# A change to a kernel

A Trainium2 kernel in raw Bass. Each change is traced through the code before it is run; then its result is given, and at the end why.

## The inputs

From the reference program:

~~~python
kernel_name = 'mk_adj_resnorm_d4_adj_r2_e2d566'
~~~

The reference program's inputs, by name, type and shape:

~~~text
x: float32 [4096, 128]
adj: float32 [4096, 4096]
L0_gnn_W_in: float32 [128, 128]
L0_gnn_W_out: float32 [128, 128]
L1_gnn_t: float32 [1]
L1_gnn_alpha: float32 [1]
L1_gnn_W: float32 [128, 128]
L1_gnn_b: float32 [128]
L2_gnn_W0: float32 [3, 128, 128]
L2_gnn_b0: float32 [128]
L2_gnn_W1: float32 [3, 128, 128]
L2_gnn_b1: float32 [128]
L3_gnn_beta1: float32 [1]
L3_gnn_beta2: float32 [1]
~~~

## The kernel

This version passes the check below. Parts that the changes do not touch are left out, as marked.

~~~python
import concourse.bass as bass
from concourse import mybir
from contextlib import ExitStack
def build_gnn_stack(nc, x, adj, w_in, w_out, alpha, w1t, b1, w2a, b2a, w2b, b2b, beta1, beta2, out):
    fp32 = mybir.dt.float32
    fp32r = mybir.dt.float32r
    ALU = mybir.AluOpType
    ACT = mybir.ActivationFunctionType
    AX = mybir.AxisListType
    P = 128
    N, D = x.shape
    NT = N // P
    Q = 32
    NA = P // Q
    RANGE = N // NA
    CH = 512
    NCH = N // CH
    TPC = CH // P
    GR = CH // Q
    NQ = 4
    QC = RANGE // NQ
    NU = 2 * NQ
    SETS = QC // Q // 2
    FR = 4
    TR = 4
    OC = N // 2
    OT = 2
    NO = NT // OT
    EPS = 1e-5
    NEG = -1e9
    LEAK = 0.3
    NORM_MIN2 = 1e-24
    KINDS = ["in", "l1", "cheb1", "cheb2", "cheb1", "cheb2f"]
    AGG_DVE = [1, 3, 5]
    X_PASSES = [0, 1, 3, 5]
    LN_PASSES = [0, 1, 5]
    ELU_PASSES = [3, 5]
    FOLD_PASSES = [0, 1, 2, 3, 4]
    def nth(passes, p, k):
        return NCH * passes.index(p) + k
    ctx = ExitStack()
    with ctx:
        def sb(name, shape, dt=fp32):
            return ctx.enter_context(nc.sbuf_tensor(name, shape, dt))
        def sem(name):
            return ctx.enter_context(nc.semaphore(name))
        sc = sb("sc", [P, 3])
        ident = sb("ident", [P, P])
# ... lines 49 to 56 left out
        with ExitStack() as passes_ctx:
            def sb_a(name, shape, dt=fp32):
                return passes_ctx.enter_context(nc.sbuf_tensor(name, shape, dt))
# ... lines 60 to 84 left out
        PT2 = 2 * P
        pt_h = sb("pt_h", [P, NT, PT2], fp32r)
        pt_l = sb("pt_l", [P, NT, PT2], fp32r)
        k_h = sb("k_h", [P, N], fp32r)
        k_l = sb("k_l", [P, N], fp32r)
        v_h = sb("v_h", [P, NT, D], fp32r)
        v_l = sb("v_l", [P, NT, D], fp32r)
        o_s = sb("o_s", [P, PT2])
# ... lines 93 to 95 left out
        hk = sb("hk", [P, PT2])
# ... lines 97 to 104 left out
        x3_d = nc.dram_tensor("x3_d", [N, D], fp32, kind="Internal").ap()
        h_d = nc.dram_tensor("h_d", [N, D], fp32, kind="Internal").ap()
        hk_d = nc.dram_tensor("hk_d", [P, N], fp32, kind="Internal").ap()
        psum = ctx.enter_context(nc.psum_tensor("psum", [P, 8, CH], fp32))
# ... lines 109 to 148 left out
        max_ready = sem("max_ready")
        exp_done = sem("exp_done")
        tp_done = sem("tp_done")
        ev_high = sem("ev_high")
        ev_low = sem("ev_low")
        k_high = sem("k_high")
        k_split = sem("k_split")
        v_high = sem("v_high")
        v_split = sem("v_split")
        q_raw = sem("q_raw")
        q_made = sem("q_made")
        qh_ready = sem("qh_ready")
        ql_ready = sem("ql_ready")
        pv_done = sem("pv_done")
        o_staged = sem("o_staged")
        ot_ready = sem("ot_ready")
        h_done = sem("h_done")
        h_ready = sem("h_ready")
        hs_ready = sem("hs_ready")
        hss_ready = sem("hss_ready")
# ... lines 169 to 172 left out
        hx_ready = sem("hx_ready")
        hk_ready = sem("hk_ready")
        hk_stored = sem("hk_stored")
        hk_free = sem("hk_free")
        x3_stored = sem("x3_stored")
# ... lines 178 to 182 left out
        def pairs(eng, body):
            body(0, 0)
            body(1, 1)
            with eng.Fori(1, NCH // 2) as m:
                body(m * 2, 0)
                body(m * 2 + 1, 1)
        def before(passes, p, k):
            whole = NCH * len([q for q in passes if q < p])
            return whole + k if p in passes else whole
        def wait_apart(eng, semaphore, value):
            eng.wait_ge(semaphore, value)
            eng.sem_inc(carried, 1)
        def wait_some(eng, semaphore, value):
            if not (isinstance(value, int) and value <= 0):
                eng.wait_ge(semaphore, value)
        def attention(eng, step):
            for tt in range(4):
                step(0, tt, True, tt >= 2, False)
            with eng.Fori(1, NT // 4 - 1) as g:
                for tt in range(4):
                    step(g, tt, True, True, tt % 2 == 0)
            for tt in range(4):
                step(NT // 4 - 1, tt, True, True, tt % 2 == 0)
            step(NT // 4, 0, False, True, True)
            step(NT // 4, 1, False, True, False)
            step(NT // 4, 2, False, False, True)
        def next_tile(g, tt):
            return (g, tt + 1) if tt < 3 else (g + 1, 0)
        def pt_cut(w, tt):
            return (slice(None), slice(4 * w, 4 * w + 4), slice(tt % 2 * P, (tt % 2 + 1) * P))
        def row(ap):
            return ap.rearrange("p a d -> p (a d)")
        class Steps:
            def __init__(self, eng, semaphore, base):
                self.eng, self.semaphore, self.base, self.n = eng, semaphore, base, 0
            def inc(self, instruction):
                instruction.then_inc(self.semaphore, 1)
                self.n += 1
            def wait(self):
                self.eng.wait_ge(self.semaphore, self.base + self.n)
        block = ctx.enter_context(nc.Block())
        @block.sync
        def _(sp):
            for sweep in range(2):
                for n in range(NO):
# ... lines 228 to 230 left out
                    src = adj[n * OT * P:(n + 1) * OT * P, sweep * OC:(sweep + 1) * OC]
                    sp.dma_start(ring[:, n % FR, :].rearrange("p (t c) -> p t c", t=OT),
                                 src.rearrange("(t p) c -> p t c", p=P)).then_inc(loaded[n % FR], 16)
            sp.wait_ge(o_pe, 2 * NO + FR)
            sp.wait_ge(o_act, OT * (2 * NO + FR))
            sp.wait_ge(o_dve, 2 * NO + FR)
            for p in range(6):
                with sp.Fori(0, NCH) as k:
                    for h in range(NQ):
                        wait_apart(sp, transposed, k * (2 * NQ) + (2 * NQ * NCH * p + 2 * h + 2))
                        for a in range(NA):
# ... lines 242 to 244 left out
                            sp.dma_start(dst, src.rearrange("(g q) c -> q g c", q=Q)).then_inc(loaded[h], 16)
            sp.wait_ge(transposed, 2 * NQ * NCH * 6 + 2 * FR)
            for layer in range(2):
                if layer == 1:
                    sp.wait_ge(pv_done, NT // 2)
                    sp.wait_ge(hk_stored, 16 * (NT // 2))
                    sp.dma_start(xt[:, :], hk_d).then_inc(h_loaded[0], 16)
                    sp.wait_ge(h_stored, 16 * (NT // 2))
                    sp.dma_start(xn[:, :, :], h_d.rearrange("(t p) d -> p t d", p=P)).then_inc(h_loaded[1], 16)
                with sp.Fori(0, NT // 4) as g:
                    for tt in range(4):
                        wait_apart(sp, tp_done, g * 32 + (8 * NT * layer + 8 * tt + 8))
                        sp.dma_start(ring[:, tt, :], adj[bass.ds(g * 4 * P + tt * P, P), :])\
                          .then_inc(loaded[tt], 16)
        N_CONSTS = 11
        LOADS_O = 2 * NO // FR * 16
        LOADS_P = LOADS_O + 6 * NCH * NA * 16
        @block.tensor
        def _(pe):
            pe.sem_inc(o_pe, FR)
            pe.sem_inc(mm_done, TR)
            pe.sem_inc(y_ready, 1)
# ... lines 267 to 272 left out
            with pe.Fori(0, 2) as sweep:
                pe.wait_ge(o_res, sweep + 1)
                for n in range(NO):
                    pe.wait_ge(loaded[n % FR], sweep * (LOADS_O // 2) + 16 * (n // FR + 1))
                    tile = ring[:, n % FR, :].rearrange("p (t c) -> p t c", t=OT)
                    for t in range(OT):
# ... lines 279 to 292 left out
            for p in range(6):
# ... lines 294 to 296 left out
                def multiply(k, parity, u):
                    pe.wait_ge(transposed, NU * NCH * p + k * NU + u + 1 + 2 * FR)
                    for s in range(SETS):
                        b = u * SETS + s
                        last = nc.tensor.matmul(psum[:, parity, :], xf[:, p % 2, b, :], tring[:, u % TR, s, :],
                                                start=(b == 0), stop=(b == NT - 1))
                    last.then_inc(mm_done, 1)
                def rows(k):
# ... lines 305 to 308 left out
                    for t in range(TPC):
                        o = psum[:, 2, t * D:(t + 1) * D]
                        cut = slice(t * P, (t + 1) * P)
                        if kind == "in":
                            last = nc.tensor.matmul(o, agg_s[:, cut], w_in_s[:, :], start=True, stop=True)
                        elif kind == "l1":
                            last = nc.tensor.matmul(o, agg_s[:, cut], w1_s[:, :], start=True, stop=True)
                        elif kind == "cheb1":
                            last = nc.tensor.transpose(o, agg_s[:, cut], ident[:, :])
                        else:
                            w = w2_s[:, (p - 3) // 2]
                            nc.tensor.matmul(o, st0[:, cut], w[:, 0, :], start=True, stop=False)
                            nc.tensor.matmul(o, st1[:, cut], w[:, 1, :], start=False, stop=False)
                            last = nc.tensor.matmul(o, agg_s[:, cut], w[:, 2, :], start=False, stop=True)
                    last.then_inc(y_ready, 1)
                def columns(k):
                    if p not in X_PASSES:
                        return
                    src = ys
                    if p == 5:
                        src = ns
                        pe.wait_ge(ns_ready, k + 1)
                    else:
                        pe.wait_ge(ys_ready, NCH * p + k + 1)
                    pe.wait_ge(xt_done, before(X_PASSES, p, k) + 1)
                    for t in range(TPC):
                        last = nc.tensor.transpose(psum[:, 3, t * P:(t + 1) * P], src[:, t, :], ident[:, :])
                    last.then_inc(x_ready, 1)
                def chunk(k, parity):
                    first = isinstance(k, int) and k == 0
                    for u in range(NU):
                        multiply(k, parity, u)
                        if u == 1 and not first:
                            rows(k - 1)
                    if not first:
                        columns(k - 1)
                pairs(pe, chunk)
                rows(NCH - 1)
                columns(NCH - 1)
            for layer in range(2):
                R0 = NT * layer
                G0 = NT // 2 * layer
                pe.wait_ge(k_split, 4 * (layer + 1))
                def step(g, tt, scores, back, pending):
                    if scores:
                        pe.wait_ge(ql_ready, g * 4 + (R0 + tt + 1))
                    for q in range(4):
                        if scores:
                            pe.wait_ge(s_masked, g * 16 + (4 * (R0 + tt) + q + 1))
                            slot = tt % 2
                            for weights, parts in ((q_h, (k_h, k_l)), (q_l, (k_h,))):
                                for c in range(2):
                                    j = (2 * q + c) * CH
                                    for part in parts:
                                        last = nc.tensor.matmul(psum[:, 2 * (q % 2) + c, :], weights[:, slot, :],
                                                                part[:, j:j + CH],
                                                                start=(weights is q_h and part is k_h),
                                                                stop=(weights is q_l), skip_group_check=True)
                            last.then_inc(s_ready, 1)
                        if q == 0 and pending:
                            G = g * 2 + (tt // 2 - 2)
                            pe.wait_ge(o_staged, G + (G0 + 1))
                            if layer == 0:
                                pe.wait_ge(hk_ready, G + 1)
                            else:
                                pe.wait_ge(h_ready, G + G0)
                            for t in range(2):
                                last = nc.tensor.transpose(psum[:, 7, t * P:(t + 1) * P],
                                                           o_s[:, t * P:(t + 1) * P], ident[:, :])
                            last.then_inc(ot_ready, 1)
                        if back:
                            if q == 0:
                                pe.wait_ge(exp_done, g * 4 + (R0 + tt - 1))
                            for w in (2 * q, 2 * q + 1):
                                pe.wait_ge(ev_low, g * 32 + (8 * (R0 + tt - 2) + w + 1))
                                for i in range(4):
                                    u = 4 * w + i
                                    last = nc.tensor.transpose(psum[:, 4 + w % 2, i * P:(i + 1) * P],
                                                               ring[:, (tt - 2) % 4, u * P:(u + 1) * P], ident[:, :])
                                last.then_inc(tp_done, 1)
                    if pending and layer == 0:
                        pe.wait_ge(hns_ready, g * 2 + (tt // 2 - 1))
                        for t in range(2):
                            last = nc.tensor.transpose(psum[:, 7, PT2 + t * P:PT2 + (t + 1) * P],
                                                       hz[:, t, :], ident[:, :])
                        last.then_inc(hx_ready, 1)
                    if back and tt % 2:
                        pe.wait_ge(ev_low, g * 32 + (8 * (R0 + tt - 1) + 2))
                        pe.wait_ge(v_split, 2 * (layer + 1))
                        for u in range(NT):
                            for v, probs in ((v_h, pt_h), (v_h, pt_l), (v_l, pt_h)):
                                last = nc.tensor.matmul(psum[:, 6, 0:PT2], v[:, u, :], probs[:, u, :],
                                                        start=(u == 0 and v is v_h and probs is pt_h),
                                                        stop=(u == NT - 1 and v is v_l))
                        last.then_inc(pv_done, 1)
                attention(pe, step)
        SWEEP_STEPS = NO * OT + 4
        POST_STEPS = {"in": 2, "l1": 3, "cheb1": 0, "cheb2": 1, "cheb2f": 6}
        H_STEPS = (2, 5)
        @block.vector
        def _(ve):
            ve.sem_inc(o_dve, FR)
            ve.sem_inc(o_res, 1)
            ve.sem_inc(transposed, 2 * FR)
            ve.sem_inc(y_used, 1)
            ve.sem_inc(s_masked, 2)
            ve.sem_inc(ev_low, 2)
            ve.wait_ge(x_in, 16 * (1 + NA))
            ve.wait_ge(consts, 16 * N_CONSTS)
            deg_c = psum[:, 4, 0:NT // 2]
            with ve.Fori(0, 2) as sweep:
                steps = Steps(ve, dve_step, sweep * SWEEP_STEPS)
                acc = psum[:, 4:8, :].rearrange("p b c -> p (b c)")
                for n in range(NO):
                    ve.wait_ge(loaded[n % FR], sweep * (LOADS_O // 2) + 16 * (n // FR + 1))
                    tile = ring[:, n % FR, :].rearrange("p (t c) -> p t c", t=OT)
                    for t in range(OT):
                        if n + t == 0:
                            ins = nc.vector.tensor_copy(acc, tile[:, t, :])
                        else:
                            steps.wait()
                            ins = nc.vector.tensor_tensor(acc, acc, tile[:, t, :], ALU.add)
# ... lines 431 to 450 left out
            steps = Steps(ve, dve_step, 2 * SWEEP_STEPS)
            ve.wait_ge(o_act, OT * (2 * NO + FR))
            ve.wait_ge(o_res, 3)
            deg = rowp[:, 0, :]
# ... lines 455 to 477 left out
            def moments(steps, src, tiles):
                for t in range(tiles):
                    last = nc.vector.bn_stats(stats[:, t, :], src[:, t, :])
                steps.inc(last)
                wait_apart(ve, steps.semaphore, steps.base + steps.n)
                for t in range(tiles):
                    last = nc.vector.bn_aggr(mv[:, t, :], stats[:, t, :])
                steps.inc(last)
                steps.wait()
                nc.vector.tensor_scalar(var_s[:, 0:tiles], mv[:, 0:tiles, 1], EPS, None, ALU.add).then_inc(var_ready, 1)
# ... lines 488 to 490 left out
                def transpose(k, u):
                    if u % 2 == 0:
                        ve.wait_ge(loaded[u // 2], LOADS_O + 16 * NA * (NCH * p + 1) + k * (16 * NA))
                    ve.wait_ge(mm_done, NU * NCH * p + k * NU + u + 1)
                    src = ring[:, u // 2, :].rearrange("p (g b q) -> p g b q", g=GR, q=Q)
                    src = src[:, :, u % 2 * SETS:(u % 2 + 1) * SETS, :]
                    dst = tring[:, u % TR].rearrange("p b (g q) -> p g b q", q=Q)
                    nc.vector.transpose(dst, src).then_inc(transposed, 1)
# ... lines 499 to 513 left out
                def ys_free(k):
                    wait_some(ve, xn_copied, before(LN_PASSES, p, k))
                    wait_some(ve, folded, before(FOLD_PASSES, p, k) * (16 * NA))
                    wait_some(ve, x_ready, before(X_PASSES, p, k))
                    if p == 5:
                        wait_some(ve, x3_stored, k * 16)
                def layernorm(k, p_index, src):
                    ve.wait_ge(rstd_ready, k + (p_index + 1))
                    for t in range(TPC):
                        last = nc.vector.tensor_scalar(ys[:, t, :], src[:, t, :], mv[:, t, 0:1], rstd[:, t:t + 1],
                                                       ALU.subtract, ALU.mult)
                    last.then_inc(ys_ready, 1)
# ... lines 526 to 609 left out
                def chunk(k, parity):
                    first = isinstance(k, int) and k == 0
                    for u in range(NU):
                        transpose(k, u)
                        if u == 1 and not first:
                            aggregate(k - 1, 1 - parity)
                        if 3 <= u <= 6 and not first:
                            epilogue(k - 1, u - 3)
# ... lines 618 to 626 left out
            for layer in range(2):
                R0 = NT * layer
                G0 = NT // 2 * layer
                def mask(g, tt):
                    ve.wait_ge(loaded[tt], LOADS_P + 16 * (NT // 4 * layer + 1) + g * 16)
                    nc.vector.tensor_scalar(ring[:, tt, :], ring[:, tt, :], 0.0, NEG, ALU.is_le, ALU.mult)\
                      .then_inc(masked, 1)
                def query_low(g, tt):
                    ve.wait_ge(qh_ready, g * 4 + (R0 + tt + 1))
                    nc.vector.tensor_tensor(q_l[:, tt % 2, :], q_f[:, 1, :], q_h[:, tt % 2, :].bitcast(fp32),
                                            ALU.subtract).then_inc(ql_ready, 1)
                def values_low(part):
                    ve.wait_ge(v_high, 2 * layer + part + 1)
                    half = slice(part * (NT // 2), (part + 1) * (NT // 2))
                    nc.vector.tensor_tensor(v_l[:, half, :], xn[:, half, :], v_h[:, half, :].bitcast(fp32),
                                            ALU.subtract).then_inc(v_split, 1)
                def finish(g, tt):
                    G = g * 2 + (tt // 2 - 2)
                    steps = Steps(ve, h_done, G * H_STEPS[layer] + h_base)
                    ve.wait_ge(ot_ready, G + (G0 + 2))
                    steps.inc(nc.vector.reciprocal(rsum[:, :], esum[:, bass.ds(G * 2, 2)]))
                    steps.wait()
                    for t in range(2):
                        last = nc.vector.tensor_scalar(hr[:, t, :], psum[:, 7, t * D:(t + 1) * D],
                                                       rsum[:, t:t + 1], None, ALU.mult)
                    last.then_inc(h_ready, 1)
                    ve.wait_ge(h_ready, G + (G0 + 1))
                    if layer == 0:
                        ve.wait_ge(hy_free, G + 1)
                        nc.vector.scalar_tensor_tensor(hy[:, :, :], hr[:, :, :], LEAK, hr[:, :, :],
                                                       ALU.mult, ALU.max).then_inc(hs_ready, 1)
                        ve.wait_ge(hs_ready, G + 1)
                        for t in range(2):
                            last = nc.vector.tensor_tensor_reduce(out=hr[:, t, :], in0=hy[:, t, :], in1=hy[:, t, :],
                                                                  scale=1.0, scalar=0.0, op0=ALU.mult, op1=ALU.add,
                                                                  accum_out=ss[:, t:t + 1])
                        steps.inc(last)
                        steps.wait()
                        nc.vector.tensor_scalar(ss[:, 0:2], ss[:, 0:2], NORM_MIN2, None, ALU.max)\
                          .then_inc(hss_ready, 1)
                        ve.wait_ge(hrn_ready, G + 1)
                        for t in range(2):
                            last = nc.vector.tensor_scalar(hz[:, t, :], hy[:, t, :], rn[:, t:t + 1], None, ALU.mult)
                        last.then_inc(hns_ready, 1)
                    else:
                        steps.inc(nc.vector.scalar_tensor_tensor(hy[:, :, :], hr[:, :, :], LEAK, hr[:, :, :],
                                                                 ALU.mult, ALU.max))
                        steps.wait()
                        ve.wait_ge(x3_loaded, G * 16 + 16)
                        steps.inc(nc.vector.tensor_tensor(hy[:, :, :], hy[:, :, :], x3_s[:, :, :], ALU.add))
                        steps.wait()
                        moments(steps, hy, 2)
                        ve.wait_ge(rstd_ready, G + (3 * NCH + 1))
                        ve.wait_ge(out_free, G + 1)
                        for t in range(2):
                            last = nc.vector.tensor_scalar(hz[:, t, :], hy[:, t, :], mv[:, t, 0:1], rstd[:, t:t + 1],
                                                           ALU.subtract, ALU.mult)
                        last.then_inc(out_ready, 1)
                    assert steps.n == H_STEPS[layer], steps.n
                def step(g, tt, scores, back, pending):
                    last_tile = isinstance(g, int) and g * 4 + tt == NT - 1
                    if scores:
                        ve.wait_ge(masked, g * 4 + (R0 + tt + 1))
                    for q in range(4):
                        if scores:
                            wait_apart(ve, s_ready, g * 16 + (4 * (R0 + tt) + q + 1))
                            b = 2 * (q % 2)
                            part = ring[:, tt, q * 2 * CH:(q + 1) * 2 * CH]
                            nc.vector.tensor_tensor_reduce(
                                out=part, in0=psum[:, b:b + 2, :].rearrange("p b c -> p (b c)"), in1=part,
                                scale=1.0, scalar=-3e38, op0=ALU.add, op1=ALU.max,
                                accum_out=mx[:, tt % 2, q:q + 1]).then_inc(s_masked, 1)
                        if back:
                            for w in (2 * q, 2 * q + 1):
                                ve.wait_ge(ev_high, g * 32 + (8 * (R0 + tt - 2) + w + 1))
                                cut = pt_cut(w, tt)
                                nc.vector.tensor_tensor(pt_l[cut], psum[:, 4 + w % 2, :].rearrange(
                                    "p (u i) -> p u i", i=P), pt_h[cut].bitcast(fp32), ALU.subtract)\
                                  .then_inc(ev_low, 1)
                        if q == 0 and scores and not last_tile:
                            query_low(*next_tile(g, tt))
                        if pending and q == 1:
                            finish(g, tt)
                    if scores:
                        ve.wait_ge(s_masked, g * 16 + (4 * (R0 + tt) + 6))
                        nc.vector.tensor_reduce(out=nmx[:, tt:tt + 1], in_=mx[:, tt % 2, :], axis=AX.X, op=ALU.max,
                                                negate=True).then_inc(max_ready, 1)
                        if not last_tile:
                            mask(*next_tile(g, tt))
                    if isinstance(g, int) and g == 0 and tt < 2:
                        values_low(tt)
                for part in range(4):
                    cut = slice(part * (N // 4), (part + 1) * (N // 4))
                    ve.wait_ge(k_high, 4 * layer + part + 1)
                    nc.vector.tensor_tensor(k_l[:, cut], xt[:, cut], k_h[:, cut].bitcast(fp32), ALU.subtract)\
                      .then_inc(k_split, 1)
                query_low(0, 0)
                mask(0, 0)
                attention(ve, step)
                h_base += NT // 2 * H_STEPS[layer]
        @block.scalar
        def _(act):
            act.sem_inc(o_act, OT * FR)
            act.sem_inc(xt_done, 1)
            act.sem_inc(hk_ready, 1)
            act.dma_start(xn[:, :, :], x.rearrange("(t p) d -> p t d", p=P)).then_inc(x_in, 16)
            for a in range(NA):
# ... lines 734 to 746 left out
            with act.Fori(0, 2) as sweep:
                for n in range(NO):
                    act.wait_ge(loaded[n % FR], sweep * (LOADS_O // 2) + 16 * (n // FR + 1))
                    tile = ring[:, n % FR, :].rearrange("p (t c) -> p t c", t=OT)
                    for t in range(OT):
                        act.wait_ge(o_act, sweep * (OT * NO) + (OT * (FR + n) + t))
                        nc.scalar.activation(junk, tile[:, t, :], ACT.Copy,
                                             accum_out=rowp[:, bass.ds(sweep, 1), n * OT + t:n * OT + t + 1]
                                             .rearrange("p a b -> p (a b)")).then_inc(o_act, 1)
                act.wait_ge(o_mm, sweep + 1)
                act.wait_ge(o_pe, sweep * NO + (NO + FR))
                nc.scalar.activation(out_s, psum[:, 0:4, :].rearrange("p b c -> p (b c)"), ACT.Copy)\
                  .then_inc(o_copied, 1)
                act.wait_ge(o_dve, sweep * NO + (NO + FR))
                nc.scalar.activation(col_s, psum[:, 4:8, :].rearrange("p b c -> p (b c)"), ACT.Copy)\
                  .then_inc(o_copied, 1)
            act.wait_ge(consts, 16 * N_CONSTS)
            for p in range(6):
                kind = KINDS[p]
                def stage(k, parity):
                    cut = bass.ds(k * CH, CH)
                    act.wait_ge(y_ready, k + (NCH * p + 1))
                    if kind in ("cheb2", "cheb2f"):
                        act.wait_ge(xt_done, before(X_PASSES, p, 0) + 1)
                        nc.scalar.activation(st0[:, :], xt[:, cut], ACT.Copy)
                        act.wait_ge(agg_act, NCH * p)
                        nc.scalar.activation(st1[:, :], t1t[:, cut], ACT.Copy).then_inc(agg_act, 1)
                        return
                    act.wait_ge(mm_done, k * NU + (NU * (NCH * p + 1) + TR))
# ... lines 776 to 778 left out
                    elif kind == "in":
                        nc.scalar.activation(agg_s[:, :], psum[:, parity, :], ACT.Copy).then_inc(agg_act, 1)
                    else:
                        wait_some(act, agg_act, NCH * p)
                        nc.scalar.activation(t1t[:, cut], psum[:, parity, :], ACT.Copy)
                        nc.scalar.activation(agg_s[:, :], psum[:, parity, :], ACT.Copy).then_inc(agg_act, 1)
                def elu(k):
                    if p in ELU_PASSES:
                        act.wait_ge(elu_in, k + (before(ELU_PASSES, p, 0) + 1))
                        nc.scalar.activation(ns[:, :, :], ns[:, :, :], ACT.Exp).then_inc(elu_out, 1)
                def columns(k):
                    if p in X_PASSES:
                        wait_apart(act, x_ready, k + (before(X_PASSES, p, 0) + 1))
                        nc.scalar.activation(xt[:, bass.ds(k * CH, CH)], psum[:, 3, :], ACT.Copy).then_inc(xt_done, 1)
                def chunk(k, parity):
                    stage(k, parity)
                    if not (isinstance(k, int) and k == 0):
                        columns(k - 1)
                    elu(k)
# ... lines 798 to 800 left out
            act.wait_ge(xn_copied, 3 * NCH)
            for layer in range(2):
                R0 = NT * layer
                G0 = NT // 2 * layer
                if layer == 1:
                    act.wait_ge(h_loaded[0], 16)
                for part in range(4):
                    cut = slice(part * (N // 4), (part + 1) * (N // 4))
                    nc.scalar.activation(k_h[:, cut], xt[:, cut], ACT.Copy).then_inc(k_high, 1)
                def query_high(g, tt):
                    act.wait_ge(q_made, g * 4 + (R0 + tt + 1))
                    nc.scalar.activation(q_h[:, tt % 2, :], q_f[:, 1, :], ACT.Copy).then_inc(qh_ready, 1)
                def step(g, tt, scores, back, pending):
                    last_tile = isinstance(g, int) and g * 4 + tt == NT - 1
                    G = g * 2 + (tt // 2 - 2)
                    if scores and not last_tile:
                        query_high(*next_tile(g, tt))
                    if pending:
                        act.wait_ge(pv_done, G + (G0 + 1))
                        act.wait_ge(ot_ready, G + (G0 + 1))
                        nc.scalar.activation(o_s[:, :], psum[:, 6, 0:PT2], ACT.Copy).then_inc(o_staged, 1)
                    if back:
                        if isinstance(g, int) and g == 0 and tt == 2:
                            act.wait_ge(v_split, 2 * (layer + 1))
                        for w in range(8):
                            act.wait_ge(tp_done, g * 32 + (8 * (R0 + tt - 2) + w + 1 + 8 * FR))
                            nc.scalar.activation(pt_h[pt_cut(w, tt)], psum[:, 4 + w % 2, :].rearrange(
                                "p (u i) -> p u i", i=P), ACT.Copy).then_inc(ev_high, 1)
                    if pending and layer == 0:
                        act.wait_ge(hk_free, G + 1)
                        act.wait_ge(hx_ready, G + 1)
                        nc.scalar.activation(hk[:, :], psum[:, 7, PT2:2 * PT2], ACT.Copy).then_inc(hk_ready, 1)
                    if scores:
                        act.wait_ge(max_ready, g * 4 + (R0 + tt + 1))
                        nc.scalar.activation(ring[:, tt, :], ring[:, tt, :], ACT.Exp, bias=nmx[:, tt:tt + 1],
                                             accum_out=esum[:, bass.ds(g * 4 + tt, 1)]).then_inc(exp_done, 1)
                query_high(0, 0)
                if layer == 1:
                    act.wait_ge(h_loaded[1], 16)
                for part in range(2):
                    half = slice(part * (NT // 2), (part + 1) * (NT // 2))
                    nc.scalar.activation(v_h[:, half, :], xn[:, half, :], ACT.Copy).then_inc(v_high, 1)
                attention(act, step)
        @block.gpsimd
        def _(pool):
            nc.gpsimd.memset(ones[:, :], 1.0).then_inc(ident_ready, 1)
            nc.gpsimd.memset(mhalf[:, :], -0.5).then_inc(ident_ready, 1)
            nc.gpsimd.memset(ident[:, :], 0.0).then_inc(ident_ready, 1)
            pool.wait_ge(ident_ready, 3)
            nc.gpsimd.affine_select(out=ident[:, :], in_=ident[:, :], compare_op=ALU.not_equal, fill=1.0,
                                    base=0, pattern=[[-1, P]], channel_multiplier=1).then_inc(ident_ready, 1)
            pool.sem_inc(hy_free, 1)
# ... lines 853 to 877 left out
            for layer in range(2):
                R0 = NT * layer
                def query(g, tt):
                    if not (layer == 0 and isinstance(g, int) and g * 4 + tt == 0):
                        pool.wait_ge(ql_ready, g * 4 + (R0 + tt))
                    cut = bass.ds(g * (4 * P) + tt * P, P)
                    nc.gpsimd.tensor_tensor(q_f[:, 0, :], k_h[:, cut].bitcast(fp32), k_l[:, cut].bitcast(fp32),
                                            ALU.add).then_inc(q_raw, 1)
                    wait_apart(pool, q_raw, g * 4 + (R0 + tt + 1))
                    nc.gpsimd.tensor_scalar(q_f[:, 1, :], q_f[:, 0, :], sc[:, 1 + layer:2 + layer], None, ALU.mult)\
                      .then_inc(q_made, 1)
                def x3_rows(G):
                    return bass.ds(G * PT2, PT2)
                def step(g, tt, scores, back, pending):
                    G = g * 2 + (tt // 2 - 2)
                    if scores and not (isinstance(g, int) and g * 4 + tt == NT - 1):
                        query(*next_tile(g, tt))
                    if pending and layer == 0:
                        wait_apart(pool, hs_ready, G + 1)
                        pool.dma_start(h_d[x3_rows(G), :].rearrange("(t p) d -> p t d", p=P), hy[:, :, :])\
                          .then_inc(h_stored, 16)
                        pool.wait_ge(hss_ready, G + 1)
                        nc.gpsimd.tensor_tensor(rn[:, 0:2], ss[:, 0:2], mhalf[:, 0:2], ALU.pow).then_inc(hrn_ready, 1)
                        pool.wait_ge(h_stored, G * 16 + 16)
                        pool.sem_inc(hy_free, 1)
                        wait_apart(pool, hk_ready, G + 2)
                        pool.dma_start(hk_d[:, x3_rows(G)], hk[:, :]).then_inc(hk_stored, 16)
                        pool.wait_ge(hk_stored, G * 16 + 16)
                        pool.sem_inc(hk_free, 1)
                    if pending and layer == 1:
                        pool.wait_ge(var_ready, G + (3 * NCH + 1))
                        nc.gpsimd.tensor_tensor(rstd[:, 0:2], var_s[:, 0:2], mhalf[:, 0:2], ALU.pow)\
                          .then_inc(rstd_ready, 1)
                        wait_apart(pool, out_ready, G + 1)
                        pool.dma_start(out[x3_rows(G), :].rearrange("(t p) d -> p t d", p=P), hz[:, :, :])\
                          .then_inc(out_done, 16)
                        if not (isinstance(g, int) and g * 2 + tt // 2 - 2 == NT // 2 - 1):
                            pool.dma_start(x3_s[:, :, :], x3_d[x3_rows(G + 1), :].rearrange("(t p) d -> p t d", p=P))\
                              .then_inc(x3_loaded, 16)
                        pool.wait_ge(out_done, G * 16 + 16)
                        pool.sem_inc(out_free, 1)
                pool.wait_ge(k_split, 4 * (layer + 1))
                if layer == 1:
                    pool.sem_inc(out_free, 1)
                    pool.dma_start(x3_s[:, :, :], x3_d[0:PT2, :].rearrange("(t p) d -> p t d", p=P))\
                      .then_inc(x3_loaded, 16)
                query(0, 0)
                attention(pool, step)
            pool.wait_ge(out_done, 16 * (NT // 2))
    return nc
_INS = ["x", "adj", "L0_gnn_W_in", "L0_gnn_W_out", "L1_gnn_alpha", "L1_gnn_W", "L1_gnn_b",
        "L2_gnn_W0", "L2_gnn_b0", "L2_gnn_W1", "L2_gnn_b1", "L3_gnn_beta1", "L3_gnn_beta2"]
def kernel(**inputs):
# ... lines 931 to 933 left out
    from concourse.bass_utils import run_bass_kernel_spmd
    nc = bacc.Bacc("TRN2", target_bir_lowering=False, num_devices=1)
    arrays, args = {}, []
    for name in _INS:
# ... lines 938 to 942 left out
        args.append(nc.dram_tensor(f"in_{name}_dram", a.shape, mybir.dt.from_np(a.dtype),
                                   kind="ExternalInput").ap())
    out = nc.dram_tensor("out_dram", (4096, 128), mybir.dt.float32, kind="ExternalOutput").ap()
# ... lines 946 to 949 left out
~~~

## The check

Each version is built for the chip and then run in the instruction-level simulator with its race detector on. The run must end, and the outputs must be finite and agree with the reference within bounds. A version can fail by a data race, a semaphore race, a deadlock, NaN or inf, wrong values, a read of memory that it has not written, or a refusal by the build. The simulator fills memory that was never written with NaN and refuses most reads of bytes that still belong to an earlier tile.

## Change 1, to the kernel above

~~~diff
--- before.py
+++ after.py
@@ -200,12 +200,11 @@
                 step(0, tt, True, tt >= 2, False)
             with eng.Fori(1, NT // 4 - 1) as g:
                 for tt in range(4):
-                    step(g, tt, True, True, tt % 2 == 0)
+                    step(g, tt, True, True, True)
             for tt in range(4):
-                step(NT // 4 - 1, tt, True, True, tt % 2 == 0)
-            step(NT // 4, 0, False, True, True)
-            step(NT // 4, 1, False, True, False)
-            step(NT // 4, 2, False, False, True)
+                step(NT // 4 - 1, tt, True, True, True)
+            for tt in range(4):
+                step(NT // 4, tt, False, tt < 2, True)
         def next_tile(g, tt):
             return (g, tt + 1) if tt < 3 else (g + 1, 0)
         def pt_cut(w, tt):
@@ -349,7 +348,15 @@
                 R0 = NT * layer
                 G0 = NT // 2 * layer
                 pe.wait_ge(k_split, 4 * (layer + 1))
-                def step(g, tt, scores, back, pending):
+                def product(block, last_of_all=False):
+                    for u in range(4 * block, 4 * block + 4):
+                        for v, probs in ((v_h, pt_h), (v_h, pt_l), (v_l, pt_h)):
+                            last = nc.tensor.matmul(psum[:, 6, 0:PT2], v[:, u, :], probs[:, u, :],
+                                                    start=(u == 0 and v is v_h and probs is pt_h),
+                                                    stop=(u == NT - 1 and v is v_l))
+                    if last_of_all:
+                        last.then_inc(pv_done, 1)
+                def step(g, tt, scores, back, ends):
                     if scores:
                         pe.wait_ge(ql_ready, g * 4 + (R0 + tt + 1))
                     for q in range(4):
@@ -365,42 +372,40 @@
                                                                 start=(weights is q_h and part is k_h),
                                                                 stop=(weights is q_l), skip_group_check=True)
                             last.then_inc(s_ready, 1)
-                        if q == 0 and pending:
-                            G = g * 2 + (tt // 2 - 2)
-                            pe.wait_ge(o_staged, G + (G0 + 1))
-                            if layer == 0:
-                                pe.wait_ge(hk_ready, G + 1)
-                            else:
-                                pe.wait_ge(h_ready, G + G0)
-                            for t in range(2):
-                                last = nc.tensor.transpose(psum[:, 7, t * P:(t + 1) * P],
-                                                           o_s[:, t * P:(t + 1) * P], ident[:, :])
-                            last.then_inc(ot_ready, 1)
-                        if back:
-                            if q == 0:
-                                pe.wait_ge(exp_done, g * 4 + (R0 + tt - 1))
-                            for w in (2 * q, 2 * q + 1):
+                        if back and q == 0:
+                            pe.wait_ge(exp_done, g * 4 + (R0 + tt - 1))
+                        for w in (2 * q, 2 * q + 1):
+                            if ends and tt % 2 == 0 and w < 4:
+                                product(w + 4, last_of_all=(w == 3))
+                            if back:
                                 pe.wait_ge(ev_low, g * 32 + (8 * (R0 + tt - 2) + w + 1))
                                 for i in range(4):
                                     u = 4 * w + i
                                     last = nc.tensor.transpose(psum[:, 4 + w % 2, i * P:(i + 1) * P],
                                                                ring[:, (tt - 2) % 4, u * P:(u + 1) * P], ident[:, :])
                                 last.then_inc(tp_done, 1)
-                    if pending and layer == 0:
+                            if back and tt % 2 and w >= 4:
+                                if w == 4:
+                                    pe.wait_ge(v_split, 2 * (layer + 1))
+                                pe.wait_ge(ev_low, g * 32 + (8 * (R0 + tt - 2) + w - 4 + 1 + 2))
+                                product(w - 4)
+                    if ends and tt % 2 == 0:
+                        G = g * 2 + (tt // 2 - 2)
+                        pe.wait_ge(o_staged, G + (G0 + 1))
+                        if layer == 0:
+                            pe.wait_ge(hk_ready, G + 1)
+                        else:
+                            pe.wait_ge(h_ready, G + G0)
+                        for t in range(2):
+                            last = nc.tensor.transpose(psum[:, 7, t * P:(t + 1) * P],
+                                                       o_s[:, t * P:(t + 1) * P], ident[:, :])
+                        last.then_inc(ot_ready, 1)
+                    if ends and tt % 2 and layer == 0:
                         pe.wait_ge(hns_ready, g * 2 + (tt // 2 - 1))
                         for t in range(2):
                             last = nc.tensor.transpose(psum[:, 7, PT2 + t * P:PT2 + (t + 1) * P],
                                                        hz[:, t, :], ident[:, :])
                         last.then_inc(hx_ready, 1)
-                    if back and tt % 2:
-                        pe.wait_ge(ev_low, g * 32 + (8 * (R0 + tt - 1) + 2))
-                        pe.wait_ge(v_split, 2 * (layer + 1))
-                        for u in range(NT):
-                            for v, probs in ((v_h, pt_h), (v_h, pt_l), (v_l, pt_h)):
-                                last = nc.tensor.matmul(psum[:, 6, 0:PT2], v[:, u, :], probs[:, u, :],
-                                                        start=(u == 0 and v is v_h and probs is pt_h),
-                                                        stop=(u == NT - 1 and v is v_l))
-                        last.then_inc(pv_done, 1)
                 attention(pe, step)
         SWEEP_STEPS = NO * OT + 4
         POST_STEPS = {"in": 2, "l1": 3, "cheb1": 0, "cheb2": 1, "cheb2f": 6}
@@ -683,7 +688,7 @@
                                                            ALU.subtract, ALU.mult)
                         last.then_inc(out_ready, 1)
                     assert steps.n == H_STEPS[layer], steps.n
-                def step(g, tt, scores, back, pending):
+                def step(g, tt, scores, back, ends):
                     last_tile = isinstance(g, int) and g * 4 + tt == NT - 1
                     if scores:
                         ve.wait_ge(masked, g * 4 + (R0 + tt + 1))
@@ -703,15 +708,14 @@
                                 nc.vector.tensor_tensor(pt_l[cut], psum[:, 4 + w % 2, :].rearrange(
                                     "p (u i) -> p u i", i=P), pt_h[cut].bitcast(fp32), ALU.subtract)\
                                   .then_inc(ev_low, 1)
-                        if q == 0 and scores and not last_tile:
-                            query_low(*next_tile(g, tt))
-                        if pending and q == 1:
+                        if ends and tt % 2 and q == 1:
                             finish(g, tt)
                     if scores:
                         ve.wait_ge(s_masked, g * 16 + (4 * (R0 + tt) + 6))
                         nc.vector.tensor_reduce(out=nmx[:, tt:tt + 1], in_=mx[:, tt % 2, :], axis=AX.X, op=ALU.max,
                                                 negate=True).then_inc(max_ready, 1)
                         if not last_tile:
+                            query_low(*next_tile(g, tt))
                             mask(*next_tile(g, tt))
                     if isinstance(g, int) and g == 0 and tt < 2:
                         values_low(tt)
@@ -810,23 +814,24 @@
                 def query_high(g, tt):
                     act.wait_ge(q_made, g * 4 + (R0 + tt + 1))
                     nc.scalar.activation(q_h[:, tt % 2, :], q_f[:, 1, :], ACT.Copy).then_inc(qh_ready, 1)
-                def step(g, tt, scores, back, pending):
+                def step(g, tt, scores, back, ends):
                     last_tile = isinstance(g, int) and g * 4 + tt == NT - 1
                     G = g * 2 + (tt // 2 - 2)
-                    if scores and not last_tile:
-                        query_high(*next_tile(g, tt))
-                    if pending:
-                        act.wait_ge(pv_done, G + (G0 + 1))
-                        act.wait_ge(ot_ready, G + (G0 + 1))
-                        nc.scalar.activation(o_s[:, :], psum[:, 6, 0:PT2], ACT.Copy).then_inc(o_staged, 1)
-                    if back:
-                        if isinstance(g, int) and g == 0 and tt == 2:
+                    for w in range(8):
+                        if ends and tt % 2 == 0 and w == 4:
+                            act.wait_ge(pv_done, G + (G0 + 1))
+                            act.wait_ge(ot_ready, G + (G0 + 1))
+                            nc.scalar.activation(o_s[:, :], psum[:, 6, 0:PT2], ACT.Copy).then_inc(o_staged, 1)
+                        if w == 6 and scores and not last_tile:
+                            query_high(*next_tile(g, tt))
+                        if not back:
+                            continue
+                        if w == 0 and isinstance(g, int) and g == 0 and tt == 2:
                             act.wait_ge(v_split, 2 * (layer + 1))
-                        for w in range(8):
-                            act.wait_ge(tp_done, g * 32 + (8 * (R0 + tt - 2) + w + 1 + 8 * FR))
-                            nc.scalar.activation(pt_h[pt_cut(w, tt)], psum[:, 4 + w % 2, :].rearrange(
-                                "p (u i) -> p u i", i=P), ACT.Copy).then_inc(ev_high, 1)
-                    if pending and layer == 0:
+                        act.wait_ge(tp_done, g * 32 + (8 * (R0 + tt - 2) + w + 1 + 8 * FR))
+                        nc.scalar.activation(pt_h[pt_cut(w, tt)], psum[:, 4 + w % 2, :].rearrange(
+                            "p (u i) -> p u i", i=P), ACT.Copy).then_inc(ev_high, 1)
+                    if ends and tt % 2 and layer == 0:
                         act.wait_ge(hk_free, G + 1)
                         act.wait_ge(hx_ready, G + 1)
                         nc.scalar.activation(hk[:, :], psum[:, 7, PT2:2 * PT2], ACT.Copy).then_inc(hk_ready, 1)
@@ -888,23 +893,23 @@
                       .then_inc(q_made, 1)
                 def x3_rows(G):
                     return bass.ds(G * PT2, PT2)
-                def step(g, tt, scores, back, pending):
+                def step(g, tt, scores, back, ends):
                     G = g * 2 + (tt // 2 - 2)
                     if scores and not (isinstance(g, int) and g * 4 + tt == NT - 1):
                         query(*next_tile(g, tt))
-                    if pending and layer == 0:
+                    if ends and tt % 2 and layer == 0:
                         wait_apart(pool, hs_ready, G + 1)
                         pool.dma_start(h_d[x3_rows(G), :].rearrange("(t p) d -> p t d", p=P), hy[:, :, :])\
                           .then_inc(h_stored, 16)
                         pool.wait_ge(hss_ready, G + 1)
                         nc.gpsimd.tensor_tensor(rn[:, 0:2], ss[:, 0:2], mhalf[:, 0:2], ALU.pow).then_inc(hrn_ready, 1)
+                        wait_apart(pool, hk_ready, G + 2)
+                        pool.dma_start(hk_d[:, x3_rows(G)], hk[:, :]).then_inc(hk_stored, 16)
                         pool.wait_ge(h_stored, G * 16 + 16)
                         pool.sem_inc(hy_free, 1)
-                        wait_apart(pool, hk_ready, G + 2)
-                        pool.dma_start(hk_d[:, x3_rows(G)], hk[:, :]).then_inc(hk_stored, 16)
                         pool.wait_ge(hk_stored, G * 16 + 16)
                         pool.sem_inc(hk_free, 1)
-                    if pending and layer == 1:
+                    if ends and tt % 2 and layer == 1:
                         pool.wait_ge(var_ready, G + (3 * NCH + 1))
                         nc.gpsimd.tensor_tensor(rstd[:, 0:2], var_s[:, 0:2], mhalf[:, 0:2], ALU.pow)\
                           .then_inc(rstd_ready, 1)
~~~

### Trace

1. Hunks in order.
- `attention`: the last argument becomes `ends`, True on every step from g=1. The drain is `step(NT // 4, tt, False, tt < 2, True)` for tt=0..3.
- PE: `product(block)` does 12 matmuls into bank 6 and reads `v_h`, `v_l`, `pt_h`, `pt_l`. Blocks 0..3 run on odd tiles at w=4..7, and blocks 4..7 on the next even tile at w=0..3. `pv_done` comes with block 7. The `o_s` transposes into bank 7 move to the end of even steps, and the `hz` transposes to the end of odd steps. The old single product goes, with its waits `ev_low >= 8*(R0+tt-1)+2` and `v_split`.
- VE: `finish` runs on odd tiles at q=1. `query_low` moves behind `max_ready`.
- ACT: the `o_s` copy sits at w=4 of even tiles, `query_high` at w=6, and the `hk` copy on odd tiles.
- Pool: the stores run on odd tiles, and the `hk_d` store precedes the wait on `h_stored`.

2. Indices. NT=32, so NT//4=8. G = g*2 + tt//2 - 2 gives 0 at (1,0) and (1,1), 1 at (1,2) and (1,3), 14 at (8,0) and (8,1), 15 at (8,2) and (8,3). That is 16 pairs per layer. Pair 0 (tiles 0,1) is transposed in steps (0,2) and (0,3). Its blocks 0..3 run in (0,3) and 4..7 in (1,0), where G=0. The counts agree with `NT // 2`.

3. Is bank 6 overwritten before ACT has copied it? ACT copies after `pv_done >= G+G0+1`, and PE waits `o_staged >= G+G0+1` at the end of the same even step. Block 0 with `start` comes in the next odd step at w=4, behind that wait.

4. Are `pt_h`/`pt_l` overwritten while still to be read? In an even step ACT writes block w, slot 0, only after `tp_done` of transpose w. Blocks 0..3 were read by products in the previous odd step, and blocks 4..7 by products at w=0..3 of this even step. All are issued before transpose w=4, and matmuls complete in program order. In an odd step, slot 1's old blocks were all read by the even step before. Each overwrite is therefore behind `tp_done`.

5. Do the products on odd tiles see finished data? `ev_low` starts at 2, so with B = 8 * (index of the tile being transposed), eviction of block b gives B+b+3. The line `ev_low, ... + w - 4 + 1 + 2` asks B+(w-4)+3, exactly block w-4. Slot 0 of those blocks was evicted in the step before, below this count. `v_split` is waited at w=4.

6. Do the products on even tiles see finished data? They read slot 1 of the previous tile's blocks 4..7, which needs B'+7, B'+8, B'+9, B'+10. No wait stands with `product(w + 4)`.
- The last `ev_low` wait of the odd step is at w=7: B'+8. That covers blocks 4 and 5.
- Middle trip, even step with `back`, B=B'+8: transpose w=0 waits B+1=B'+9, so block 6 is covered before `product(6)` at w=2. Transpose w=1 waits B+2=B'+10, so block 7 is covered before `product(7)`.
So the cover for blocks 6 and 7 comes from the `if back:` waits of the even step itself.

7. The last pair: does the cover hold in step (8,2)? There `back` is `tt < 2`, False, and `scores` is False. The waits `pe.wait_ge(ev_low, ...)` and `exp_done` are both under `back`, and `s_masked` and `ql_ready` are under `scores`. PE runs product(4), product(5), product(6), product(7) with no wait at all. Real numbers in layer 0: step (8,1) transposes tile 31, B'=248. PE's last `ev_low` wait is 256 (w=7). Block 6's low part raises `ev_low` to 257 and block 7's raises it to 258. Nothing asks for either.

8. Might another semaphore order them? After w=7 of (8,1), PE waits `hns_ready >= 8*2 + (0-1) = 15`. VE raises it inside `finish`, called at `ends and tt % 2 and q == 1`. In VE's stream that is behind evictions w=0..3 and ahead of w=4..7, so it says nothing about blocks 6 and 7. `hns_ready` depends on Pool's `hrn_ready`, also earlier. The ACT writes of `pt_h` for w=6,7 follow `tp_done`, which PE itself raises; that orders them after PE's transposes, not before PE's products. `o_staged` is waited only after all four products. The removed `ev_low >= 8*(R0+tt-1)+2`, at (8,1) 258, was the wait that covered this.
Hence in (8,2) the PE read of `pt_h[:, 24:32, 128:256]` and `pt_l` of the same blocks is unordered with ACT's and VE's writes. The 24 matmuls of products 4 and 5 may give time, but time is not an order.

9. Does a deadlock come first?
- ACT even step: w=4 waits `pv_done`, raised by PE at w=3 before transpose 3. PE needs only `ev_low` from earlier blocks and `s_masked`, both of which VE gives. `ot_ready >= G+G0+1` belongs to the previous pair.
- `query_high` at w=6 needs `q_made`; Pool's query(next) needs `ql_ready` of the current tile, given at the end of VE's previous step. VE's `query_low` needs that `qh_ready`, and `max_ready` has already been raised. PE wants `ql_ready` only in the next step.
- Odd step, layer 0: `finish` waits `ot_ready` from the end of the even step; Pool gives `hrn_ready`; PE ends with `hns_ready`, then `hx_ready`; ACT copies `hk`; Pool waits `hk_ready >= G+2`, then frees `hy`. The next `finish` is two steps on, so freeing later makes no cycle. The initial increment of `ot_ready` is in a left-out line.
No cycle.

10. `q_h`, `q_l` slots: the write for tile tt+1 follows Pool's wait on `ql_ready` of tile tt, raised after VE had seen all `s_ready` of tile tt-1, the last reader of that slot. VE's own `q_l` write follows `s_ready` of tile tt. Ordered.

11. Bank 7: the even end waits `hk_ready >= G+1` or `h_ready >= G+G0` for the previous readers; the odd end writes the upper half after `hns_ready`, when `finish` has read the lower half. ACT's `hk` copy is waited before the next `o_s` transposes. No collision.

12. Weighing: the loops up to (8,1) hold by their counts. In (8,2) of layer 0, products 6 and 7 read probabilities with no wait for their eviction, on every schedule unordered, and the same recurs in layer 1. A detector that follows semaphores should report it before any value is compared; wrong values or stale data would only come after. The forecast is a data race on `pt_h`/`pt_l` in the drain.

Verdict before the run: it fails with a data race (chance of passing: 6 in 100).

### Result

The version failed with a data race.

~~~text
RaceCondition: Single-core race (core 0)
READ(pt_h) without proper synchronization with prior op WRITE(pt_h) which is Activation instruction #566, but this READ is only synchronized with Activation instructions through #565.
Prior Instruction I-10705 : ACT Activation wait:S[tp_done]>=287 out=[dt.float32r@pt_h_set+6272:[[8192, 128], [256, 4], [1, 128]]] in=[dt.float32@psum_set+2048:[[4096, 128], [1, 512]], 0, 1, 0] func=ActivationFunctionType.Copy  update:S[ev_high]++1
Current Instruction I-4332 :  PE Matmult out=[dt.float32@psum_set+3072:[[4096, 128], [1, 256]]] in=[dt.float32r@pt_h_set+6144:[[8192, 128], [1, 256]], dt.float32r@v_h_set+3072:[[4096, 128], [1, 128]]] start_tensor_calc=False stop_tensor_calc=False tile_size=(128, 128) tile_position=(0, 0) 
~~~

## Trying a fix

Step 7 already found this. The write is ACT's copy for block 6 of tile 31 (`tp_done` >= 287, `pt_h` offset 6272). The read is a matmul of `product(6)` in (8,2) (offset 6144, u = 24). A repair supplies `ev_low` waits up to 258 before the products where `back` is False.

~~~diff
--- before.py
+++ after.py
@@ -377,4 +377,6 @@
                         for w in (2 * q, 2 * q + 1):
                             if ends and tt % 2 == 0 and w < 4:
+                                if not back:
+                                    pe.wait_ge(ev_low, g * 32 + (8 * (R0 + tt - 3) + w + 4 + 3))
                                 product(w + 4, last_of_all=(w == 3))
                             if back:
~~~

In (8,2) the four waits ask 255 to 258 in layer 0 and 256 more in layer 1, exactly the evictions of blocks 4 to 7. VE raises each count after it has waited for `ev_high`, so both halves are covered. VE reaches them in (8,1) without needing PE's step (8,2), so no cycle appears, and the loops are unchanged. The risk is a fault in layer 1 or the final stores that the first report hid; their counts look sound. Chance of passing: 88 in 100.

The patched version passed the check.

The run confirms that the race is gone and that nothing behind it fails, layer 1 included; the patched version was not run on a chip. The patch cures the fault and gives up only the overlap of `product(6)` and `product(7)` with unfinished evictions in (8,2). The waits for 255 and 256 there add nothing, since (8,1) has already waited for 256. No other printed place needs mending: earlier even steps that run products have `back` True.

## Why change 1 failed

A product must be ordered behind the eviction of each block it reads, by a wait of its own or by an earlier wait of PE. Before the change one wait stood ahead of the whole product, `ev_low >= g*32 + 8*(R0+tt-1)+2` under `if back and tt % 2:`, in the same step as the last transposes, so no later flag mattered.

The rule comes from the message and the Trainium skill's architecture page, which calls unsynced concurrent access a real hazard. A chip could read stale probabilities. No hardware run shows how often.

The trace in hindsight. The forecast was right, and by the true cause. Step 7 decided it, with step 8 excluding other semaphores.

Step 6, "The last `ev_low` wait of the odd step is at w=7: B'+8", and step 7, "PE's last `ev_low` wait is 256 (w=7)": the last is the product's wait, B'+6 = 254. 256 is the highest, so the conclusion holds.

Step 9, "PE needs only `ev_low` from earlier blocks and `s_masked`": PE also waits `exp_done` and `ql_ready`. ACT's previous tiles and VE's previous step raise these, so no cycle follows.

Step 9 left the initial `ot_ready` to an unprinted line. The patched version's pass settles the deadlock doubt in the simulator. The failing run stopped in layer 0, so the recurrence in layer 1 was not seen without the patch.

To carry over. When one wait is replaced by waits spread over a software pipeline, recount the drain steps: a read covered only by a wait under a flag, such as `back` or `scores` here, loses its cover where that flag is False.
